# A change to a kernel

A Trainium2 kernel in raw Bass. Each change is traced through the code before it is run; then its result is given, and at the end why.

## The inputs

From the reference program:

~~~python
kernel_name = 'mk_recurrent_d2_jaxref_r8_8aaf3b'
~~~

The reference program's inputs, by name, type and shape:

~~~text
L0_attn_hidden: float32 [1, 2048, 128]
L0_attn_norm1_w: float32 [128]
L0_attn_norm2_w: float32 [128]
L0_attn_g_wq: float32 [128, 128]
L0_attn_g_kv_down: float32 [128, 32]
L0_attn_g_k_up: float32 [32, 32]
L0_attn_g_v_up: float32 [32, 32]
L0_attn_g_wo: float32 [128, 128]
L0_attn_l_wq: float32 [128, 128]
L0_attn_l_wk: float32 [128, 32]
L0_attn_l_wv: float32 [128, 32]
L0_attn_l_wo: float32 [128, 128]
L0_ffn_shared_up: float32 [1, 128, 512]
L0_ffn_shared_down: float32 [1, 512, 128]
L0_ffn_routed_up: float32 [8, 128, 512]
L0_ffn_routed_down: float32 [8, 512, 128]
L0_ffn_router_w: float32 [128, 8]
L1_attn_Uq: float32 [8, 16, 32]
L1_attn_Vq: float32 [8, 32, 16]
L1_attn_bq: float32 [8, 16]
L1_attn_Uk: float32 [8, 16, 32]
L1_attn_Vk: float32 [8, 32, 16]
L1_attn_bk: float32 [8, 16]
L1_attn_Uv: float32 [8, 16, 32]
L1_attn_Vv: float32 [8, 32, 16]
L1_attn_bv: float32 [8, 16]
L1_ffn_gate_w: float32 [8, 128]
L1_ffn_experts_gate_up: float32 [8, 352, 128]
L1_ffn_experts_down: float32 [8, 128, 176]
L1_ffn_shared_gate_w: float32 [352, 128]
L1_ffn_shared_up_w: float32 [352, 128]
L1_ffn_shared_down_w: float32 [128, 352]
L1_ffn_shared_expert_gate_w: float32 [1, 128]
~~~

## The kernel

This version passes the check below. Parts that the changes do not touch are left out, as marked.

~~~python
from contextlib import ExitStack
import concourse.bass as bass
from concourse import mybir
P = 128
T = 2048
GT = 512
TPG = GT // P
NG = T // GT
NT = T // P
HQ, HKV, HD = 16, 4, 8
HQK = HQ + HKV
H1, HD1 = 8, 16
# ... lines 13 to 21 left out
F0, FC0 = 512, 4
E0 = 8
I1 = 176
IR1 = I1 - P
UP_AT = 64
# ... lines 27 to 113 left out
class MoeSems:
    def __init__(self, sem, prefix):
        self.up = sem(prefix + "_up")
        self.hid = sem(prefix + "_hid")
        self.dn = sem(prefix + "_dn")
        self.acc = sem(prefix + "_acc")
class BlockSems:
    def __init__(self, sem, prefix):
# ... lines 122 to 127 left out
        self.up = sem(prefix + "_up")
        self.hid = sem(prefix + "_hid")
        self.dn = sem(prefix + "_dn")
# ... lines 131 to 139 left out
def build(nc, A):
    F32, BF, HF = mybir.dt.float32, mybir.dt.bfloat16, mybir.dt.float16
    ALU, ACT, AX = mybir.AluOpType, mybir.ActivationFunctionType, mybir.AxisListType
    ds = bass.ds
    V, S_, PE_, G_ = nc.vector, nc.scalar, nc.tensor, nc.gpsimd
    ctx = ExitStack()
    with ctx:
# ... lines 147 to 157 left out
        ring = sb("ring", [P, 4, 2 * GT])
# ... lines 159 to 175 left out
        wup = sb("wup", [P, 2, F0])
        wdn = sb("wdn", [P, 2, FC0, P])
        oT = sb("oT", [P, 2, GT])
# ... lines 179 to 181 left out
        aT_st = sb("aT_st", [P, GT])
        yT_st = sb("yT_st", [P, GT])
# ... lines 184 to 188 left out
        cen = ring[:, 2, 0:GT].rearrange("p (t n) -> p t n", t=TPG)
        sq_ln = ring[:, 2, GT:2 * GT].rearrange("p (t n) -> p t n", t=TPG)
# ... lines 191 to 196 left out
        pT = sb("pT", [P, 6, GT], BF)
# ... lines 198 to 206 left out
        zerob = sb("zerob", [P, GT], BF)
# ... lines 208 to 216 left out
        ps = ctx.enter_context(nc.psum_tensor("ps", [P, 8, 512], F32))
# ... lines 218 to 221 left out
        scr = nc.dram_tensor("parts_dram", (NG, P, 6, GT), BF, kind="Internal").ap()
# ... lines 223 to 225 left out
        lrV = ring[:, 0, 0:3 * 2 * P].rearrange("p (m c n) -> p m c n", m=3, c=2)
        tri_in, band_in = ring[:, 3, 0:P], ring[:, 3, P:P + LW]
        lrU = ring[:, 1, 0:3 * 2 * P].rearrange("p (m c n) -> p m c n", m=3, c=2)
# ... lines 229 to 236 left out
        M0, M1 = MoeSems(sem, "m0"), MoeSems(sem, "m1")
        MB, MC = BlockSems(sem, "mb"), BlockSems(sem, "mc")
        s_xzero, w0 = sem("s_xzero"), [sem("w0_%d" % i) for i in range(4)]
        mc_sg, wc = sem("mc_sg"), [sem("wc_%d" % i) for i in range(2)]
# ... lines 241 to 250 left out
        first = [(ident[:, :], A.ident), (kvdT[:, :], A.kvdT), (kvup[:, :], A.kvup),
                 (wqkv[:, 0, 0:P], A.g_wq), (normw[:, :], A.normw), (rw0[:, :], A.router0)]
        consts = [(cosT[:, :, :, :], A.cosT), (sinT[:, :, :, :], A.sinT), (tri_in, A.tri), (band_in, A.band),
                  (lrV, A.lrV), (lrU, A.lrU), (wqkv[:, 1, :], A.l_wqkv), (wo[:, 0, :], A.wo[:, 0, :]),
                  (rw1[:, :], A.router1), (bias1[:, :], A.bias1)]
        for m in range(4):
            for a in range(2):
                row = 64 * (m // 2) + 32 * a + 16 * (m % 2)
                consts.append((wo[32 * m + 16 * a:32 * m + 16 * a + 16, 1, :], A.wo[row:row + 16, 1, :]))
        ALL_FIRST, ALL_CONST = 16 * len(first), 16 * len(consts)
        def grp(buf, it):
            return buf[:, ds(TPG * it, TPG), :]
        def cols(it):
            return ds(GT * it, GT)
        S = PrepSems(sem, "p")
# ... lines 266 to 279 left out
        def q_slots(lo):
            return qparts.rearrange("p t a n -> p (t a n)").rearrange("p (r x) -> p r x", x=KS0)[:, :, 2 * lo * HD:]\
                .rearrange("p r (c d) -> p r c d", d=HD)[:, :, 0:2, :]
        def k_slots(lo):
            return kparts.rearrange("p t a n -> p (t a n)").rearrange("p (r c x) -> p r c x", c=8, x=2 * HD)\
                [:, :, :, lo * HD:(lo + 1) * HD]
# ... lines 286 to 289 left out
        def mean_square(link, src, stat, inv_n, eps, done):
            link(V.tensor_reduce(stat[0], src, AX.X, ALU.add))
            V.tensor_scalar(stat[1], stat[0], inv_n, eps, ALU.mult, ALU.add).then_inc(done, 1)
        def act_root(stat, done):
            S_.activation(stat[2], stat[1], ACT.Sqrt).then_inc(done, 1)
        def dve_centre(dve, link, src, keep=None):
# ... lines 296 to 299 left out
            link(V.tensor_scalar(st4[:, 1, :], st4[:, 0, :], -1.0 / P, None, ALU.mult))
            V.tensor_tensor(cen, src, over(st4[:, 1, :], P), ALU.add).then_inc(S.cen, 1)
        def dve_xn(dve, link, n, to):
# ... lines 303 to 305 left out
            V.tensor_tensor(to, cen, over(st4[:, 0, :], P), ALU.mult).then_inc(S.xn, 1)
        def pe_transpose(src, bank, done):
            for t in range(TPG):
                last = PE_.transpose(ps[:, bank, t * P:(t + 1) * P], src[:, t, :], ident[:, :])
            last.then_inc(done, 1)
# ... lines 311 to 313 left out
        def dve_prep0(dve, f, b, layer, beside=None):
# ... lines 315 to 317 left out
            if b is not None:
# ... lines 319 to 321 left out
                cs = cosT[:, layer, ds(TPG * b, TPG), :].unsqueeze(2)
                sn = sinT[:, layer, ds(TPG * b, TPG), :].unsqueeze(2)
                V.tensor_tensor(heads(ro), x, cs.broadcast_to(full), ALU.mult).then_inc(S.dch, 1)
                V.tensor_tensor(w[:, :, :, 0:HD:2], x[:, :, :, 1:HD:2], sn[:, :, :, 0:HD:2].broadcast_to(half),
                                ALU.mult).then_inc(S.dch, 1)
                link.k += 2
                link(V.tensor_tensor(w[:, :, :, 1:HD:2], x[:, :, :, 0:HD:2],
                                     sn[:, :, :, 1:HD:2].broadcast_to(half), ALU.mult))
# ... lines 330 to 340 left out
            if b is not None:
                dve.wait_ge(S.std3, nb + 1)
                link(V.reciprocal(st80[:, 0, :], st80[:, 2, :]))
                for rn, lo, hi in ((rn_q, 0, HQ), (rn_k, HQ, HQK)):
                    V.tensor_tensor(rn.rearrange("p (t h) d -> p t h d", t=TPG), heads(ro)[:, :, lo:hi, :],
                                    stat20(0)[:, :, lo:hi].unsqueeze(3).broadcast_to([P, TPG, hi - lo, HD]),
                                    ALU.mult).then_inc(S.rn, 1)
# ... lines 348 to 362 left out
            if f is not None:
                dve.wait_ge(S.std2, nf + 1)
                link(V.reciprocal(st4[:, 0, :], st4[:, 2, :]))
                V.tensor_tensor(y_st, grp(s_all, f) if layer else xn_st[:, :, :], over(st4[:, 0, :], P),
                                ALU.mult).then_inc(S.y, 1)
# ... lines 368 to 374 left out
        def act_prep0(act, f, b, layer, beside=None):
# ... lines 376 to 424 left out
            if f is not None:
                act.wait_ge(S.yT, nf + 1)
                S_.activation(yT_st[:, :], ps[:, 0, :], ACT.Copy, scale=normw[:, layer:layer + 1]).then_inc(S.yTc, 1)
# ... lines 428 to 434 left out
                S_.activation(v_all[:, ds(TPG * f, TPG), HKV * layer:HKV * (layer + 1), 0:HD],
                              qkv_st[:, :, NQK:NQKV].rearrange("p t (h d) -> p t h d", d=HD),
                              ACT.Copy).then_inc(S.vc, 1)
            if f is not None and layer == 0:
                act.wait_ge(S.lg, nf + 1)
                S_.activation(lg[:, ds(TPG * f, TPG), 0:E0],
# ... lines 441 to 444 left out
        def act_xnT(act, n, f):
            act.wait_ge(S.xnT, n + 1)
            S_.activation(aT_st[:, :], ps[:, 0, :], ACT.Copy).then_inc(S.xnTc, 1)
            act.wait_ge(S.xnTc, 2 * n + 1)
            S_.activation(xnT_all[:, cols(f)], aT_st[:, :], ACT.Copy).then_inc(S.xnTc, 1)
        def pe_split(src, half):
            for k in range(2):
                for t in range(TPG):
                    at = (QK_BANK + half) * 1024 + k * GT + t * P
                    last = PE_.transpose(ps_hf[:, at:at + P], src[:, t, 2 * half + k, :], identh[:, :])
            return last
        def pe_prep0(pe, f, b, layer, beside=None):
# ... lines 457 to 489 left out
            if f is not None and layer == 0:
                pe.wait_ge(S.xnTc, 2 * nf + 2)
                wait_past(pe, S.lgc, nf)
                for t in range(TPG):
                    at = 2 * NQKV + t * E0
                    last = PE_.matmul(ps[:, 1, at:at + E0], aT_st[:, t * P:(t + 1) * P], rw0[:, :],
                                      start=True, stop=True)
                last.then_inc(S.lg, 1)
            if f is not None:
                pe.wait_ge(S.yTc, nf + 1)
                for t in range(TPG):
                    last = PE_.matmul(ps[:, 1 + t // 2, (t % 2) * NQKV:(t % 2 + 1) * NQKV],
                                      yT_st[:, t * P:(t + 1) * P], wqkv[:, layer, :], start=True, stop=True)
# ... lines 503 to 510 left out
        DIAG = (((0, 0, GT, 0),), ((1, P, GT - P, 0), (3, 3 * P, P, GT - P)), ((2, 2 * P, 2 * P, 0),))
        def segments(g, block):
            kind, kb = block
            if kind is None:
                return ((kb, 0, GT, 0),)
            return tuple((TPG * g + i, q0, w, at) for i, q0, w, at in DIAG[kind])
        def wide(block):
            return 2 * P if block[0] == 2 else GT
# ... lines 519 to 523 left out
        def att0_score(pe, h, g, kv, block, u):
            if h >= 3:
                pe.wait_ge(AG.prob, h - 2)
            for kb, q0, w, at in segments(g, block):
                for j in range(2 * u, 2 * u + 2):
                    last = PE_.matmul(ps[:, 2 * (h % 3) + j % 2, at:at + w],
                                      k0s[0][KS0 * j:KS0 * (j + 1), kv, bass.ts(kb, P)],
                                      q0s[0][KS0 * j:KS0 * (j + 1), kv, g * GT + q0:(g + 1) * GT],
                                      start=True, stop=True, skip_group_check=True)
            last.then_inc(AG.score, 1)
        def att0_mask(dve, n, kind, w):
            for u in range(2):
                dve.wait_ge(AG.prob, 2 * n + u + 1)
                p = ring[:, 2 * (n % 2) + u, 0:2 * w].rearrange("p (h s q) -> p h s q", h=2, q=P)
                p = p[:, :, 0:4:3, :] if kind == 1 else p[:, :, 0:1, :]
                s = 2 if kind == 1 else 1
                V.tensor_tensor(p, p, tri[:, :].unsqueeze(1).unsqueeze(1).broadcast_to([P, 2, s, P]), ALU.mult)\
                    .then_inc(ag_msk, 1)
        def att0_pv(pe, n, g, kv, block, bank, first, last_set, masked=None):
# ... lines 543 to 547 left out
            for kb, q0, w, at in segments(g, block):
                for h in range(4):
                    x = (h % 2) * wd + at
                    last = PE_.matmul(ps[32 * h:32 * h + 32, bank, q0:GT], v_all[:, kb, kv, :],
                                      ring[:, 2 * par + h // 2, x:x + w],
# ... lines 553 to 563 left out
        def fin_transposes(pe, A_, c, bank):
# ... lines 565 to 567 left out
            for t in range(TPG):
                last = PE_.transpose(ps[:, bank, t * P:(t + 1) * P], oT[:, c % 2, t * P:(t + 1) * P], ident[:, :])
# ... lines 570 to 575 left out
        def dve_normalise(dve, A_, c, bank, g, col, hd):
# ... lines 577 to 582 left out
            V.tensor_tensor(
                o_all[:, TPG * g:TPG * (g + 1), col:col + 4 * hd].rearrange("p t (h d) -> p t h d", h=4),
                src[:, :, :, 0:hd], rden[:, :, :].unsqueeze(3).broadcast_to([P, TPG, 4, hd]),
                ALU.mult).then_inc(A_.o, 1)
# ... lines 587 to 589 left out
        def act_oT(act, n, bank=0):
            act.wait_ge(S.oT, n + 1)
            S_.activation(aT_st[:, :], ps[:, bank, :], ACT.Copy).then_inc(S.oTc, 1)
        def pe_oT(pe, n, it, bank=0):
            pe_transpose(o_all[:, TPG * it:TPG * (it + 1), :], bank, S.oT)
        def pe_oproj(pe, n, layer, bank):
            pe.wait_ge(S.oTc, n + 1)
            wait_past(pe, S.ores, n)
            for t in range(TPG):
                last = PE_.matmul(ps[:, bank, t * P:(t + 1) * P], aT_st[:, t * P:(t + 1) * P], wo[:, layer, :],
# ... lines 600 to 607 left out
        def loc_score(pe, t, m, w, first):
# ... lines 609 to 611 left out
            for a, b, kv, j in loc_heads(m):
                last = PE_.matmul(ps[:, 2 * (m % 2) + b, a * w:(a + 1) * w],
# ... lines 614 to 617 left out
        def loc_exp(act, t, m, w, late):
# ... lines 619 to 623 left out
            S_.activation(ring[:, m, 0:4 * w].rearrange("p (b q) -> p b q", b=2), ps[:, b:b + 2, 0:2 * w],
                          ACT.Exp, scale=EXP0).then_inc(AL.prob, 1)
        def loc_mask(dve, t, m, w):
            dve.wait_ge(AL.prob, 4 * t + m + 1)
            p = ring[:, m, 0:4 * w].rearrange("p (h q) -> p h q", h=4)
            V.tensor_tensor(p, p, band[:, 0:w].unsqueeze(1).broadcast_to([P, 4, w]), ALU.mult).then_inc(al_msk, 1)
        def loc_pv(pe, t, par, m, w, tile0):
            pe.wait_ge(al_msk, 4 * t + m + 1)
            for a, b, kv, j in loc_heads(m):
                ct, at = 2 * a + b, (2 * b + a) * w
                last = PE_.matmul(ps[32 * ct:32 * ct + 32, 4 + par, m * P:(m + 1) * P], v_all[:, t, HKV + kv, :],
                                  ring[:, m, at:at + P], start=(tile0 and m == 0), stop=True,
                                  skip_group_check=True)
            if w > P:
                if m == 0 and not tile0:
                    pe.wait_ge(AL.oT, t)
                for a, b, kv, j in loc_heads(m):
                    ct, at = 2 * a + b, (2 * b + a) * w
                    last = PE_.matmul(ps[32 * ct:32 * ct + 32, 5 - par, m * P:m * P + WIN], v_all[:, t, HKV + kv, :],
                                      ring[:, m, at + P:at + w], start=(m == 0), stop=True,
                                      skip_group_check=True)
            last.then_inc(AL.pv, 1)
        def loc_fin(pe, t, par):
            pe.wait_ge(AL.oT, t + 1)
            wait_past(pe, AL.o, t)
            for kv in range(HKV):
                last = PE_.transpose(ps[:, 6, kv * P:(kv + 1) * P], oT[:, par, kv * P:(kv + 1) * P], ident[:, :])
# ... lines 651 to 656 left out
        def loc_normalise(dve, t):
# ... lines 658 to 663 left out
            V.tensor_tensor(o_all[:, ds(t, 1), :].rearrange("p o (h d) -> p (o h) d", d=HD), src[:, :, 0:HD],
                            over(r, HD), ALU.mult).then_inc(AL.o, 1)
# ... lines 666 to 677 left out
        def route_probs(dve, R):
# ... lines 679 to 683 left out
            link(V.tensor_tensor(x, x, over(rs[:, 2, :], E0), ALU.mult))
# ... lines 685 to 691 left out
        def route_gates(dve, R, sig):
# ... lines 693 to 698 left out
            link(V.tensor_tensor(gates[:, :, 0:E0], lg[:, :, 0:E0], sel[:, :, :], ALU.mult))
# ... lines 700 to 710 left out
        def moe_down(pe, M, n, par, k, lhs, slot, first, midway=None):
            pe.wait_ge(M.hid, 2 * n + 2)
            if not first:
                pe.wait_ge(M.acc, n - 1)
            for t in range(TPG):
                for c in range(len(k)):
                    last = PE_.matmul(ps[:, 4 + par, t * P:(t + 1) * P], lhs(c, t),
                                      wdn[0:k[c], slot, c, :], start=(c == 0), stop=(c == len(k) - 1),
# ... lines 719 to 721 left out
            last.then_inc(M.dn, 1)
        def moe_add(dve, M, n, bank, g, gate, late):
            dve.wait_ge(M.dn, n + 1)
            if late:
                dve.wait_ge(M.acc, n)
            for t in range(TPG):
                a = acc[:, ds(TPG * g + t, 1), :].rearrange("p o d -> p (o d)")
# ... lines 729 to 731 left out
                else:
                    last = V.scalar_tensor_tensor(out=a, in0=y, scalar=gate(TPG * g + t), in1=a,
                                                  op0=ALU.mult, op1=ALU.add)
            last.then_inc(M.acc, 1)
        def hid0(par, c, lo, n):
            return ring[:, 2 * par + c // 2, (c % 2) * GT + lo:(c % 2) * GT + lo + n]
        def up_half(pe, n, g, u, slot):
            wait_past(pe, M0.hid, 2 * n + u)
            for c in (2 * u, 2 * u + 1):
                last = PE_.matmul(ps[:, 5 + c % 2, :], wup[:, slot, c * P:(c + 1) * P], xnT_all[:, cols(g)],
                                  start=True, stop=True)
            last.then_inc(M0.up, 1)
        def gelu_half(act, n, u, par, used):
            act.wait_ge(M0.up, 2 * n + u + 1)
            if u == 0:
                wait_past(act, M0.dn, used)
            S_.activation(ring[:, 2 * par + u, :], ps[:, 5:7, :].rearrange("p b n -> p (b n)"),
                          ACT.Gelu).then_inc(M0.hid, 1)
        def down_half(pe, n, par, slot, u):
            if u == 0:
                pe.wait_ge(M0.hid, 2 * n + 2)
                wait_past(pe, M0.acc, n)
            for t in (2 * u, 2 * u + 1):
                for c in range(FC0):
                    last = PE_.matmul(ps[:, 7, t * P:(t + 1) * P], hid0(par, c, t * P, P), wdn[:, slot, c, :],
                                      start=(c == 0), stop=(c == FC0 - 1), skip_group_check=True)
            if u:
                last.then_inc(M0.dn, 1)
# ... lines 760 to 782 left out
        def pe_rank(pe, R, B, bank=7):
# ... lines 784 to 786 left out
            flat = sel[:, :, :].rearrange("p t e -> p (t e)")
            PE_.matmul(ps[:, bank, 0:P], tri[:, :], flat, start=True, stop=False, skip_group_check=True)
            for s in range(1, NT):
                PE_.matmul(ps[:, bank, s * E0:P], ones[:, :], flat[:, 0:P - s * E0], start=False, stop=(s == NT - 1),
                           skip_group_check=True)
            for t in range(NT):
                PE_.matmul(ps[:, bank, P:P + E0], ones[:, :], sel[:, t, :], start=(t == 0), stop=(t == NT - 1),
                           skip_group_check=True)
            PE_.matmul(ps[:, bank, 2 * P:3 * P], ones[:, :], tri[:, :], start=True, stop=True,
                       skip_group_check=True).then_inc(B.rank, 1)
        SLOT_AT = (0, 6, 11, 15, 20, 24, 30)
        def dve_slots(dve, R, B, steps, part, bank=7):
# ... lines 799 to 809 left out
            if part == 0:
# ... lines 811 to 814 left out
                link(V.tensor_scalar(thr, nat[:, 0:NT], -1.0, float(P), ALU.add, ALU.mult))
# ... lines 816 to 818 left out
            if part == 1:
                link(V.tensor_tensor(tri8, nat[:, 0:E0].unsqueeze(2).broadcast_to(e8),
                                     nat[:, 0:E0].unsqueeze(1).broadcast_to(e8), ALU.is_ge))
                link(V.tensor_tensor(tri8, tri8, nb.unsqueeze(1).broadcast_to(e8), ALU.mult))
                link(V.tensor_reduce(cum, tri8, AX.X, ALU.add))
                link(V.tensor_tensor(base, cum, nb, ALU.subtract))
                link(V.tensor_scalar(base, base, float(P), -1.0, ALU.mult, ALU.add))
            if part == 2:
                link(V.tensor_tensor(sl, sl, base.unsqueeze(1).broadcast_to(te), ALU.add))
                link(V.tensor_tensor(w, sl, sel[:, :, :], ALU.mult))
                link(V.tensor_reduce(s2, w, AX.X, ALU.max))
                link(V.tensor_scalar(w, sl, -BIG, None, ALU.add))
            if part == 3:
                link(V.tensor_tensor(w, w, sel[:, :, :], ALU.mult))
# ... lines 833 to 843 left out
            if part == 5:
                for k, s in enumerate((s1, s2)):
                    link(V.tensor_tensor(w, sl, s.unsqueeze(2).broadcast_to(te), ALU.is_equal))
                    link(V.tensor_tensor(w, w, gates[:, :, 0:E0], ALU.mult))
                    link(V.tensor_reduce(g12[:, k, :], w, AX.X, ALU.add))
            assert link.k == SLOT_AT[part + 1] - SLOT_AT[part]
        def wup_at(n):
            s = n % 4
            return wup[:, s, :] if s < 2 else ring[:, s, 0:F0]
        def wdn_at(n):
            s = n % 4
            return wdn[:, s, :, :] if s < 2 else ring[:, s, F0:2 * F0].rearrange("p (c n) -> p c n", c=FC0)
        def hid_at(n):
            return ring[:, n % 2, 0:F0]
        def block_pe(pe, m):
            if m < NB0:
                pe.wait_ge(MB.x[m % 4], 16 * (m // 4 + 1))
                if m >= 2:
                    pe.wait_ge(MB.hid, m - 1)
                PE_.transpose(ps[:, 5 + m % 2, 0:P], xs[:, m % 4, :], ident[:, :]).then_inc(MB.xT, 1)
            if 1 <= m <= NB0:
# ... lines 865 to 867 left out
                for c in range(FC0):
                    last = PE_.matmul(ps[:, 5 + n % 2, c * P:(c + 1) * P], wup_at(n)[:, c * P:(c + 1) * P],
                                      xsT[:, n % 2, :], start=True, stop=True, skip_group_check=True)
                last.then_inc(MB.up, 1)
            if m >= 2:
                n = m - 2
                pe.wait_ge(MB.hid, n + 1)
                if n:
                    pe.wait_ge(MB.yc, n)
                for c in range(FC0):
                    last = PE_.matmul(ps[:, 7, 0:P], hid_at(n)[:, c * P:(c + 1) * P], wdn_at(n)[:, c, :],
                                      start=(c == 0), stop=(c == FC0 - 1), skip_group_check=True)
                last.then_inc(MB.dn, 1)
        def block_act(act, m):
            if m < NB0:
                act.wait_ge(MB.xT, m + 1)
                if m >= 2:
                    act.wait_ge(MB.up, m - 1)
# ... lines 886 to 889 left out
            act.wait_ge(MB.up, n + 1)
            if n >= 2:
                act.wait_ge(MB.dn, n - 1)
            S_.activation(hid_at(n), ps[:, 5 + n % 2, :], ACT.Gelu).then_inc(MB.hid, 1)
        def block_y(dve, n):
            dve.wait_ge(MB.dn, n + 1)
# ... lines 896 to 920 left out
        def routed_sp(sp):
# ... lines 922 to 925 left out
            def weights(n):
                if n < 2:
                    sp.wait_ge(M0.dn, NG)
                elif n < 4:
                    sp.wait_ge(AG.pv, N_SETS)
                else:
                    sp.wait_ge(MB.dn, n - 3)
                e = sp.value_load(eblk[0:1, n:n + 1], min_val=0, max_val=E0 - 1)
                sp.dma_start(wup_at(n), A.up0[ds(e + 1, 1)].rearrange("o d f -> (o d) f")).then_inc(w0[n % 4], 16)
                sp.dma_start(wdn_at(n), A.dn0[ds(e + 1, 1)].rearrange("o f c d -> (o f) c d"))\
# ... lines 936 to 951 left out
        def dve_gathered(dve, half):
            dve.wait_ge(MB.gat, 16 * NT * (half + 1))
            dve.wait_ge(M0.acc, NG)
            for k in range(2):
                for t in range(half * NT // 2, (half + 1) * NT // 2):
                    V.scalar_tensor_tensor(out=acc[:, t, :], in0=gather_slot(t, k), scalar=g12[:, k, t:t + 1],
                                           in1=acc[:, t, :], op0=ALU.mult, op1=ALU.add).then_inc(MB.add, 1)
                if k == 0:
                    dve.wait_ge(MB.add, NT * half + NT // 2)
        def up1(pe, n, g, slot, first, beside):
            for c in range(3):
                if not first:
                    if c != 1:
                        pe.wait_ge(m1_act, 2 * n - 1 + c // 2)
                    if c:
                        pe.wait_ge(M1.hid, 2 * n - 2 + c)
                m = (P, P, UP_AT + IR1)[c]
                last = PE_.matmul(ps[0:m, c, :], wup[:, slot, c * P:c * P + m],
                                  xnT_all[:, g * GT:(g + 1) * GT], start=True, stop=True)
                if c:
                    last.then_inc(M1.up, 1)
                beside()
        def silu1(act, n, par, late):
            act.wait_ge(M1.up, 2 * n + 1)
            if late:
                act.wait_ge(M1.hid, 2 * n - 2)
            S_.activation(ring[:, 2 * par, 0:GT], ps[:, 0, :], ACT.Silu).then_inc(m1_act, 1)
            act.wait_ge(M1.up, 2 * n + 2)
            S_.activation(ring[UP_AT:UP_AT + IR1, 2 * par, GT:2 * GT], ps[0:IR1, 2, :], ACT.Silu).then_inc(m1_act, 1)
        def mult1(dve, n, par, late):
            if late:
                dve.wait_ge(M1.dn, n - 1)
            for c, (lo, hi) in enumerate(((0, P), (UP_AT, UP_AT + IR1))):
                dve.wait_ge(m1_act, 2 * n + 1 + c)
                dve.wait_ge(M1.up, 2 * n + 1 + c)
                V.tensor_tensor(ring[lo:hi, 2 * par + 1, c * GT:(c + 1) * GT],
                                ring[lo:hi, 2 * par, c * GT:(c + 1) * GT], ps[lo:hi, 1 + c, :],
                                ALU.mult).then_inc(M1.hid, 1)
        def down1(pe, n, par, slot, first, midway=None):
            moe_down(pe, M1, n, par, (P, UP_AT + IR1),
                     lambda c, t: ring[0:(P, UP_AT + IR1)[c], 2 * par + 1, c * GT + t * P:c * GT + (t + 1) * P],
                     slot, first, midway)
        NU1 = 2 * NG
        NKB = NT
        ROW = 8 * 16
        def where1(u):
            return 4 * (u // NG), GT * (u % NG)
        def max_bank(t, kc, spare):
            if spare is None:
                return 6 + kc % 2, 2
            i = 4 * (t % 2) + kc
            return (6, 7, 6, 7, spare, 6, 7, spare)[i], (3, 3, 2, 2, 5, 3, 3, 3)[i]
        def max_product(pe, u, hd, t, kc, spare=None):
            h0, q0 = where1(u)
            bank, ago = max_bank(t, kc, spare)
            pe.wait_ge(MX.mxr, 64 * u + 16 * hd + 4 * t + kc + 3 - ago)
            PE_.matmul(ps[:, bank, :],
                       q1s[0:KS1, ds(hd + h0, 1), q0 + P * t:q0 + P * (t + 1)].rearrange("p o q -> p (o q)"),
                       k1s[0:KS1, ds(hd + h0, 1), kc * GT:(kc + 1) * GT].rearrange("p o q -> p (o q)"),
                       start=True, stop=True).then_inc(MX.mx, 1)
        def max_reduce(dve, u, hd, t, spare=None):
            m0 = 64 * u + 16 * hd + 4 * t
            for kc in range(NG):
                dve.wait_ge(MX.mx, m0 + kc + 1)
                V.tensor_reduce(mxp[:, u % 2, ds(4 * hd + t, 1), kc:kc + 1],
                                ps[:, max_bank(t, kc, spare)[0], :].unsqueeze(1), AX.X, ALU.max).then_inc(MX.mxr, 1)
        def max_early_pe(pe, p):
            max_product(pe, p // 64, p % 64 // 16, p % 16 // 4, p % 4)
        def max_early_dve(dve, p):
            dve.wait_ge(MX.mx, p + 1)
            V.tensor_reduce(mxp[:, p // 64, p % 64 // 4:p % 64 // 4 + 1, p % 4:p % 4 + 1],
                            ps[:, 6 + p % 2, :].unsqueeze(1), AX.X, ALU.max).then_inc(MX.mxr, 1)
        def max_tail_dve(dve, u):
            dve.wait_ge(MX.mxr, 64 * u + 66)
            if u:
                dve.wait_ge(MX.mnT, u)
            V.tensor_reduce(mneg[:, 0, :], mxp[:, u % 2, :, :], AX.X, ALU.max).then_inc(MX.mn, 1)
            dve.wait_ge(MX.mn, 4 * u + 1)
            V.tensor_scalar(mneg[:, 1, :], mneg[:, 0, :], -1.0, None, ALU.mult).then_inc(MX.mn, 1)
            dve.wait_ge(MX.mn, 4 * u + 2)
            V.tensor_copy(mparts[:, 0, :], mneg[:, 1, :]).then_inc(MX.mn, 1)
            dve.wait_ge(MX.mn, 4 * u + 3)
            V.tensor_tensor(mparts[:, 1, :], mneg[:, 1, :], mparts[:, 0, :], ALU.subtract).then_inc(MX.mn, 1)
        def max_tail_pe(pe, u, bank):
            pe.wait_ge(MX.mn, 4 * u + 4)
            PE_.transpose(ps_bf[0:32, bank * 1024:bank * 1024 + P], mparts[:, :, :].rearrange("p a m -> p (a m)"),
                          identb[:, :]).then_inc(MX.mnT, 1)
        def max_tail_act(act, u, bank):
            act.wait_ge(MX.mnT, u + 1)
            if u:
                act.wait_ge(MX.row, ROW * u)
            S_.activation(mT[:, :], ps_bf[0:32, bank * 1024:bank * 1024 + P], ACT.Copy).then_inc(MX.mnTc, 1)
        def max_tail_sp(sp, u):
            h0, q0 = where1(u)
            sp.wait_ge(MX.mnTc, u + 1)
            for a in range(2):
                for h in range(4):
                    sp.dma_start(q1s[KS1 + a:KS1 + a + 1, h0 + h, q0:q0 + GT],
                                 mT[16 * a + 4 * h:16 * a + 4 * h + 4, :]).then_inc(MX.row, 16)
        def att1_score(pe, n, u, kb, w, first=False):
            h0, q0 = where1(u)
            if not first:
                pe.wait_ge(AB.prob, 2 * n + w - 1)
            for h in (2 * w, 2 * w + 1):
                last = PE_.matmul(ps[:, h, :], k1s[0:KM1, h0 + h, ds(P * kb, P)],
                                  q1s[0:KM1, h0 + h, q0:q0 + GT], start=True, stop=True)
            last.then_inc(AB.score, 1)
        def att1_exp(act, n, par, late):
            for w in range(2):
                act.wait_ge(AB.score, 2 * n + w + 1)
                if late:
                    act.wait_ge(AB.pv, n - 1)
                S_.activation(ring[:, 2 * par + w, :], ps[:, 2 * w:2 * w + 2, :].rearrange("p b n -> p (b n)"),
                              ACT.Exp, scale=float(HD1) ** -0.5).then_inc(AB.prob, 1)
        def att1_pv(pe, n, par, bank, w):
            pe.wait_ge(AB.prob, 2 * n + w + 1)
            h0, _ = where1(n // NKB)
            for h in (2 * w, 2 * w + 1):
                last = PE_.matmul(ps[32 * h:32 * h + 32, bank, :], v_all[:, n % NKB, h0 + h, :],
                                  ring[:, 2 * par + w, (h % 2) * GT:(h % 2 + 1) * GT],
# ... lines 1072 to 1078 stand in the diff
        qkv_flat = qkv_st[:, :, :].rearrange("p t n -> p (t n)")
        sq_flat = sq[:, :, :].rearrange("p t n -> p (t n)")
        def early(m):
# ... lines 1082 to 1097 stand in the diff
            def maxima(n):
                while n and k[0] < at.stop:
                    max_early_pe(pe, k[0])
                    k[0] += 1
                    n -= 1
            if m < NB0:
                pe.wait_ge(MC.x[m % 4], 16 * (m // 4 + 1))
                if m >= 3:
                    pe.wait_ge(MC.hid, m - 2)
                PE_.transpose(ps[:, m % 3, 0:P], xs[:, m % 4, :], ident[:, :]).then_inc(MC.xT, 1)
            maxima(1)
            if m >= 3:
                i = m - 3
# ... lines 1111 to 1127 stand in the diff
        def b1_act(act, m):
            if m < NB0:
                act.wait_ge(MC.xT, m + 1)
                if m >= 2:
                    act.wait_ge(MC.up, m - 1)
                S_.activation(xsT[:, m % 2, :], ps[:, m % 3, 0:P], ACT.Copy).then_inc(MC.xTc, 1)
            if m >= 3:
                i = m - 3
                act.wait_ge(MC.dn, i + 1)
                if i >= 4:
                    act.wait_ge(MC.ys[i % 4], 16 * (i // 4))
                S_.activation(ys[:, i % 4, :], ps[:, 3 + i % 2, 0:P], ACT.Copy).then_inc(MC.yc, 1)
# ... lines 1140 to 1155 stand in the diff
            if i >= 4:
                sp.wait_ge(MC.xT, i - 3)
            sp.dma_start(xs[:, i % 4, :], xs_dram[i * P:(i + 1) * P, :]).then_inc(MC.x[i % 4], 16)
        def b1_weights(sp, i):
            if i >= NB0:
                return
            if i in (2, 3):
# ... lines 1163 to 1180 stand in the diff
        def gather1(t, k):
            s = 2 * (t % (NT // 2)) + k
            return xnT_all[:, s * P:(s + 1) * P] if t < NT // 2 else s_all[:, s, :]
        def dve_gathered1(dve):
            dve.wait_ge(MC.gat, 16 * 2 * NT)
            dve.wait_ge(M1.acc, 2 * NG)
            for k in range(2):
                for t in range(NT):
                    V.scalar_tensor_tensor(out=acc[:, t, :], in0=gather1(t, k), scalar=g12[:, k, t:t + 1],
                                           in1=acc[:, t, :], op0=ALU.mult, op1=ALU.add).then_inc(MC.add, 1)
                if k == 0:
                    dve.wait_ge(MC.add, NT)
        def att1_clear(pe, bank):
            for h in range(4):
                PE_.matmul(ps[32 * h:32 * h + 32, bank, :], zerob[:, 0:32], zerob[:, :], start=True, stop=False,
                           skip_group_check=True)
        B1 = (1, 2, 3, 4)
        BP = 5
        def act_prep1(act, f, b):
            if b is not None:
                act.wait_ge(S.qkvc, 2 * (2 * NG + b) + 2)
                wait_past(act, S.pT, b)
                S_.activation(parts1[:, :, 0, :], qkv_st[:, :, 0:2 * P], ACT.Copy).then_inc(S.h, 1)
                act.wait_ge(S.r1, b + 1)
                S_.activation(parts1[:, :, 1, :], res1, ACT.Copy).then_inc(S.m, 1)
            if f is not None:
                n = NG + f
                act.wait_ge(S.cen, n + 1)
                S_.activation(sq_ln, cen, ACT.Square).then_inc(S.sq, 1)
                act.wait_ge(S.var, n + 1)
                act_root(STAT4, S.std)
            if b is not None:
                S_.activation(v_all[:, ds(TPG * b, TPG), :, 0:HD1],
                              qkv_st[:, :, 2 * P:3 * P].rearrange("p t (h d) -> p t h d", d=HD1),
                              ACT.Copy).then_inc(S.vc, 1)
            if f is not None:
                act_xnT(act, n, f)
            if b is not None:
                act.wait_ge(S.pT, b + 1)
                wait_past(act, S.scr, 32 * b)
                for half in range(2):
                    S_.activation(pT[:, 3 * half:3 * half + 3, :].rearrange("p a n -> p (a n)"),
                                  ps_bf[:, BP * 1024 + 3 * GT * half:BP * 1024 + 3 * GT * (half + 1)],
                                  ACT.Copy).then_inc(S.pTc, 1)
            if f is not None:
                act.wait_ge(S.lg, n + 1)
                S_.activation(lg[:, ds(TPG * f, TPG), :],
                              ps[:, 0, 0:TPG * (E0 + 1)].rearrange("p (t e) -> p t e", t=TPG),
                              ACT.Copy).then_inc(S.lgc, 1)
        def pe_prep1(pe, f, b):
            if b is not None:
                pe.wait_ge(S.l, b + 1)
                wait_past(pe, S.pTc, 2 * b)
                for half in range(2):
                    for a in range(3):
                        for t in range(TPG):
                            at = BP * 1024 + (3 * half + a) * GT + t * P
                            last = PE_.transpose(ps_bf[:, at:at + P], parts1[:, t, a, half * P:(half + 1) * P],
                                                 identb[:, :])
                last.then_inc(S.pT, 1)
            if f is not None:
                n = NG + f
                pe.wait_ge(S.xn, n + 1)
                pe.wait_ge(S.lgc, n)
                pe_transpose(s_all[:, TPG * f:TPG * (f + 1), :], 0, S.xnT)
                pe.wait_ge(S.xnTc, 2 * n + 1)
                pe.wait_ge(S.qkvc, 2 * (n + NG))
                for t in range(TPG):
                    last = PE_.matmul(ps[:, B1[t], 0:3 * P], aT_st[:, t * P:(t + 1) * P], wl1[:, :],
                                      start=True, stop=True)
                    if t % 2:
                        last.then_inc(S.qkv, 1)
                for t in range(TPG):
                    last = PE_.matmul(ps[:, 0, t * (E0 + 1):(t + 1) * (E0 + 1)], aT_st[:, t * P:(t + 1) * P],
                                      rw1[:, :], start=True, stop=True)
                last.then_inc(S.lg, 1)
        def dve_prep1(dve, f, b):
            link = Chain(dve, S.dch, NG * (KF0[0] + KF0[1] + 2 * KB0) + (0 if f is None else f) * KF1)
            if f is not None:
                n = NG + f
                link(V.tensor_tensor(cen, grp(s_all, f), grp(acc, f), ALU.mult))
# ... lines 1262 to 1284 left out
        def load(sp, w, slot, up_src, dn_src, k, c, n_up):
            sp.dma_start(wup[:, slot, 0:n_up], up_src.rearrange("o d f -> (o d) f")).then_inc(w[slot], 16)
            sp.dma_start(wdn[0:k, slot, 0:c, :], dn_src.rearrange("o f c d -> (o f) c d")).then_inc(w[slot], 16)
        def sp_tail(sp):
            routed_sp(sp)
            def load1(x, slot):
                load(sp, w1, slot, A.up1[ds(x, 1)], A.dn1[ds(x, 1)], P, 2, 2 * P + UP_AT + IR1)
            sp.wait_ge(MB.dn, NB0)
            load1(E0, 0)
            load1(E0 + 1, 1)
            with sp.Fori(0, NG) as it:
                sp.wait_ge(AL.o, NT)
                sp.wait_ge(S.pTc, 2 * it + 2)
                for half in range(2):
                    sp.dma_start(scr[ds(it, 1), :, 3 * half:3 * half + 3, :].rearrange("o p a t -> p (o a) t"),
                                 pT[:, 3 * half:3 * half + 3, :]).then_inc(S.scr, 16)
                sp.wait_ge(S.scr, 32 * it + 32)
                for r, (a, b) in enumerate(PRODUCTS1):
                    for dst, part in ((q1s, a), (k1s, 3 + b)):
                        sp.dma_start(dst[r * HD1:(r + 1) * HD1, :, cols(it)],
                                     scr[ds(it, 1), :, part, :].rearrange("o (h d) t -> d (o h) t", d=HD1))\
                            .then_inc(s_stk1, 16)
            sp.wait_ge(MC.slot, 1)
            b1_weights(sp, 0)
            b1_weights(sp, 1)
            sp.wait_ge(MC.scat, 16 * 2 * NT)
# ... lines 1311 to 1322 left out
            with sp.Fori(0, NG) as it:
                sp.wait_ge(s_y, it + 1)
                sp.dma_start(A.out[cols(it), :].rearrange("(t p) d -> p t d", p=P),
                             grp(x_all, it)).then_inc(s_out, 16)
            sp.wait_ge(s_out, 16 * NG)
        def pool_tail(pool):
# ... lines 1329 to 1333 left out
            for par in range(2):
                G_.memset(ring[0:UP_AT, 2 * par + 1, GT:2 * GT], 0.0).then_inc(s_zero, 1)
# ... lines 1336 to 1341 left out
        def act_tail(act):
# ... lines 1343 to 1345 left out
            act.wait_ge(MB.dn, NB0)
# ... lines 1347 to 1356 left out
            S_.activation(acc[:, :, :], acc[:, :, :], ACT.Silu).then_inc(s_silu, 1)
# ... lines 1358 to 1368 left out
            act.wait_ge(M1.dn, 2 * NG)
            for u in range(NU1):
# ... lines 1371 to 1377 left out
                if u == 3:
                    act.wait_ge(MC.add, 2 * NT)
                    S_.activation(acc[:, :, :], acc[:, :, :], ACT.Silu).then_inc(s_silu, 1)
# ... lines 1381 to 1389 left out
        def pe_tail(pe):
# ... lines 1391 to 1394 left out
            pe.wait_ge(MB.hid, NB0)
# ... lines 1396 to 1427 left out
            for k in range(2 * NG):
                e, g = k // NG, k % NG
                if k == 1:
                    pe_rank(pe, R1, MC, 3)
# ... lines 1432 to 1438 left out
                up1(pe, k, g, e, k == 0, beside)
# ... lines 1440 to 1444 left out
            pe.wait_ge(M1.acc, 2 * NG)
            pe.wait_ge(M1.hid, 2 * 2 * NG)
# ... lines 1447 to 1451 left out
            pe.wait_ge(MC.yc, NB0)
            pe.wait_ge(MC.hid, NB0)
# ... lines 1454 to 1505 left out
        def dve_tail(dve):
# ... lines 1507 to 1531 left out
            for k in range(2 * NG):
# ... lines 1533 to 1535 left out
                if 1 <= k <= 3:
                    dve_slots(dve, R1, MC, R1_STEPS, 2 * k - 2, 3)
                    dve_slots(dve, R1, MC, R1_STEPS, 2 * k - 1, 3)
                for p in range(SHARED_MAX * k + 3, SHARED_MAX * (k + 1)):
                    max_early_dve(dve, p)
                if k:
                    moe_add(dve, M1, k - 1, 4 + (k - 1) % 2, (k - 1) % NG, gate1, k > 1)
            moe_add(dve, M1, 2 * NG - 1, 5, NG - 1, gate1, True)
# ... lines 1544 to 1552 left out
            def finish(u):
# ... lines 1554 to 1562 left out
                V.tensor_tensor(xn_st[:, :, :], grp(o_all, g), grp(acc, g), ALU.mult).then_inc(s_prod, 1)
# ... lines 1564 to 1585 left out
        def _(sp):
            def load_x(g, done):
                sp.dma_start(x_all[:, TPG * g:TPG * (g + 1), :],
                             A.x[GT * g:GT * (g + 1), :].rearrange("(t p) d -> p t d", p=P)).then_inc(done, 16)
# ... lines 1590 to 1596 left out
            sp.dma_start(wup[:, 1, :], A.up0[0:1].rearrange("o d f -> (o d) f")).then_inc(s_w0, 16)
            sp.dma_start(wdn[:, 1, :, :], A.dn0[0:1].rearrange("o f c d -> (o f) c d")).then_inc(s_w0, 16)
# ... lines 1599 to 1603 left out
        def _(pool):
# ... lines 1605 to 1629 left out
            pool.wait_ge(MC.slot, 1)
            pool.wait_ge(S.xn, 2 * NG)
            for t in range(NT):
                for k in range(2):
                    G_.indirect_dma_start(xs_dram, bass.IndirectOffsetOnAxis(ap=idx[:, k, t:t + 1], axis=0),
                                          s_all[:, t, :], None).then_inc(MC.scat, 16)
            pool.wait_ge(MC.scat, 16 * 2 * NT)
            for i in range(4):
                pool.wait_ge(MC.ys[i], 16 * ((NB0 - i + 3) // 4))
            for t in range(NT):
                for k in range(2):
                    G_.indirect_dma_start(gather1(t, k), None, ys_dram,
                                          bass.IndirectOffsetOnAxis(ap=idx[:, k, t:t + 1], axis=0))\
                        .then_inc(MC.gat, 16)
        @block.scalar
        def _(act):
# ... lines 1646 to 1658 left out
            act.wait_ge(M0.dn, NG)
            def exps(n, u, par, w, late):
# ... lines 1661 to 1663 left out
                S_.activation(ring[:, 2 * par + u, 0:2 * w].rearrange("p (h q) -> p h q", h=2),
                              ps[:, 2 * ((2 * n + u) % 3):2 * ((2 * n + u) % 3) + 2, 0:w], ACT.Exp,
                              scale=EXP0).then_inc(AG.prob, 1)
            for c, g, kv, n0 in plan0():
                if c == ROUTE + 1:
                    route_act(act, R0, False)
                for x, block in enumerate(blocks0(g)):
# ... lines 1671 to 1674 left out
        def _(pe):
            pe.wait_ge(s_first, ALL_FIRST)
            PE_.matmul(ps[:, 5, 0:2 * HKV * HD], kvdT[:, :], kvup[:, :], start=True, stop=True).then_inc(s_fold, 1)
            pe.wait_ge(s_foldc, 1)
            pe.wait_ge(s_ident, 2)
            def step(f, b):
                if isinstance(b, int) and b == 0:
                    pe.wait_ge(s_const, ALL_CONST)
                    for m in range(3):
                        for c in range(2):
                            last = PE_.matmul(ps[:, 4, m * P:(m + 1) * P], lrV[:, m, c, :], lrU[:, m, c, :],
# ... lines 1686 to 1691 left out
            pe.wait_ge(M0.hid, 2 * NG)
# ... lines 1693 to 1701 left out
            for c, g, kv, n0 in units:
                blocks = blocks0(g)
                for x, block in enumerate(blocks):
# ... lines 1705 to 1721 left out
        def _(dve):
# ... lines 1723 to 1732 left out
            for c, g, kv, n0 in plan0():
                for x, block in enumerate(blocks0(g)):
# ... lines 1735 to 1753 left out
def _arrays(i):
# ... lines 1755 to 1758 left out
    for n, base in enumerate((1000000.0, 10000.0)):
# ... lines 1760 to 1775 left out
    g1 = np.concatenate([gu[:, :I1], sg.reshape(2, I1, P)])
    u1 = np.concatenate([gu[:, I1:], su.reshape(2, I1, P)])
    gap = np.zeros((E1, UP_AT - IR1, P), np.float32)
    up1 = np.concatenate([g1[:, :P], u1[:, :P], g1[:, P:], gap, u1[:, P:]], axis=1).transpose(0, 2, 1)
    dn1 = np.concatenate([f["L1_ffn_experts_down"], sd.reshape(P, 2, I1).transpose(1, 0, 2)])
    dn1 = dn1.transpose(0, 2, 1)
    short = np.zeros((E1, P, P), np.float32)
    short[:, UP_AT:UP_AT + IR1] = dn1[:, P:]
    dn1 = np.stack([dn1[:, :P], short], axis=2)
    dn0 = np.concatenate([f["L0_ffn_shared_down"], f["L0_ffn_routed_down"]])
    a = dict(
# ... lines 1787 to 1802 left out
        up1=up1, dn1=dn1,
    )
    return {k: np.ascontiguousarray(v) for k, v in a.items()}
class Arrays:
    def __init__(self, a):
        self.band, self.bias1, self.cosT, self.dn0 = (
            a[x] for x in ("band", "bias1", "cosT", "dn0"))
        self.dn1, self.g_wq, self.ident, self.kvdT = (
            a[x] for x in ("dn1", "g_wq", "ident", "kvdT"))
# ... lines 1812 to 1815 left out
        self.tri, self.up0, self.up1, self.wo = (
            a[x] for x in ("tri", "up0", "up1", "wo"))
        self.x = a["x"]
def kernel(**inputs):
# ... lines 1820 to 1823 left out
    A = Arrays({name[3:]: nc.dram_tensor(name, a.shape, mybir.dt.from_np(a.dtype), kind="ExternalInput").ap()
                for name, a in arrays.items()})
    A.out = nc.dram_tensor("out_x", (T, P), mybir.dt.float32, kind="ExternalOutput").ap()
    build(nc, A)
    r = run_bass_kernel_spmd(nc, [arrays], core_ids=[0])
    return r.results[0]["out_x"].reshape(1, T, P)
~~~

## The check

Each version is built for the chip and then run in the instruction-level simulator with its race detector on. The run must end, and the outputs must be finite and agree with the reference within bounds. A version can fail by a data race, a semaphore race, a deadlock, NaN or inf, wrong values, a read of memory that it has not written, or a refusal by the build. The simulator fills memory that was never written with NaN and refuses most reads of bytes that still belong to an earlier tile.

## Change 1, to the kernel above

~~~diff
--- before.py
+++ after.py
@@ -1072,7 +1072,6 @@
                                   start=False, stop=True, skip_group_check=True)
             if w:
                 last.then_inc(AB.pv, 1)
-        E88 = I1 // 2
         SHARED_MAX = 5
         M_SHARED = 2 * NG * SHARED_MAX
         N_STEP1 = NB0 + 3
@@ -1082,16 +1081,16 @@
             n = 2 * 64 - M_SHARED
             return range(M_SHARED + n * m // N_STEP1, M_SHARED + n * (m + 1) // N_STEP1)
         TAIL_AT = 18
+        N_UP1 = 2 * P + UP_AT + IR1
         def w1_at(i):
             s = i % 4
             if s >= 2:
-                return wup[:, s - 2, 0:2 * I1], (wdn[:, s - 2, 0, :], wdn[:, s - 2, 1, :])
-            flat = sq_flat if s == 0 else qkv_flat[:, 2 * F0 // 2:]
-            return flat[:, 0:2 * I1], (flat[:, 2 * I1:2 * I1 + P], flat[:, 2 * I1 + P:2 * I1 + 2 * P])
-        def sg_at(i):
-            return qkv_flat[0:E88, 2 * P * (i % 2):2 * P * (i % 2 + 1)]
-        def h_at(i):
-            return (aT_st, yT_st)[i // 2 % 2][0:E88, 2 * P * (i % 2):2 * P * (i % 2 + 1)]
+                return wup[:, s - 2, 0:N_UP1], wdn[:, s - 2, 0:2, :]
+            flat = sq_flat if s == 0 else qkv_flat
+            return flat[:, 0:N_UP1], flat[:, N_UP1:N_UP1 + 2 * P].rearrange("p (c d) -> p c d", c=2)
+        def cell(i, x, lo, hi):
+            at = GT * x + P * (i // 2 % 2)
+            return lambda h: ring[lo:hi, 2 * (i % 2) + h, at:at + P]
         def b1_pe(pe, m):
             at = early(m)
             k = [at.start]
@@ -1111,17 +1110,17 @@
                 pe.wait_ge(MC.hid, i + 1)
                 if i >= 2:
                     pe.wait_ge(MC.yc, i - 1)
-                for c in range(2):
-                    last = PE_.matmul(ps[:, 3 + i % 2, 0:P], h_at(i)[:, c * P:(c + 1) * P], w1_at(i)[1][c][0:E88, :],
+                for c, k_rows in enumerate((P, UP_AT + IR1)):
+                    last = PE_.matmul(ps[:, 3 + i % 2, 0:P], cell(i, c, 0, k_rows)(1), w1_at(i)[1][0:k_rows, c, :],
                                       start=(c == 0), stop=(c == 1), skip_group_check=True)
                 last.then_inc(MC.dn, 1)
             maxima(1)
             if 1 <= m <= NB0:
                 i = m - 1
                 pe.wait_ge(MC.xTc, i + 1)
-                pe.wait_ge(wc[i % 2], 16 * 7 * (i // 2 + 1))
-                for c in range(4):
-                    last = PE_.matmul(ps[0:E88, i % 3, c * P:(c + 1) * P], w1_at(i)[0][:, c * E88:(c + 1) * E88],
+                pe.wait_ge(wc[i % 2], 16 * 2 * (i // 2 + 1))
+                for c, rows in enumerate((P, P, UP_AT + IR1)):
+                    last = PE_.matmul(ps[0:rows, i % 3, (c + 1) * P:(c + 2) * P], w1_at(i)[0][:, c * P:c * P + rows],
                                       xsT[:, i % 2, :], start=True, stop=True, skip_group_check=True)
                 last.then_inc(MC.up, 1)
             maxima(9)
@@ -1140,16 +1139,20 @@
             if 1 <= m <= NB0:
                 i = m - 1
                 act.wait_ge(MC.up, i + 1)
-                if i >= 2:
-                    act.wait_ge(MC.hid, i - 1)
-                S_.activation(sg_at(i), ps[0:E88, i % 3, 0:2 * P], ACT.Silu).then_inc(mc_sg, 1)
+                act.wait_ge(MC.hid, i - 3) if i >= 4 else act.wait_ge(M1.hid, 2 * 2 * NG)
+                S_.activation(cell(i, 0, 0, P)(0), ps[:, i % 3, P:2 * P], ACT.Silu).then_inc(mc_sg, 1)
+                S_.activation(cell(i, 1, UP_AT, UP_AT + IR1)(0), ps[0:IR1, i % 3, 3 * P:4 * P],
+                              ACT.Silu).then_inc(mc_sg, 1)
         def b1_dve(dve, m):
             if 1 <= m <= NB0:
                 i = m - 1
-                dve.wait_ge(mc_sg, i + 1)
-                if i >= 4:
-                    dve.wait_ge(MC.dn, i - 3)
-                V.tensor_tensor(h_at(i), sg_at(i), ps[0:E88, i % 3, 2 * P:4 * P], ALU.mult).then_inc(MC.hid, 1)
+                dve.wait_ge(MC.dn, i - 3) if i >= 4 else dve.wait_ge(M1.dn, 2 * NG)
+                dve.wait_ge(mc_sg, 2 * i + 1)
+                V.tensor_tensor(cell(i, 0, 0, P)(1), cell(i, 0, 0, P)(0), ps[:, i % 3, 2 * P:3 * P], ALU.mult)
+                dve.wait_ge(mc_sg, 2 * i + 2)
+                lo, hi = UP_AT, UP_AT + IR1
+                V.tensor_tensor(cell(i, 1, lo, hi)(1), cell(i, 1, lo, hi)(0), ps[lo:hi, i % 3, 3 * P:4 * P],
+                                ALU.mult).then_inc(MC.hid, 1)
         def b1_fetch(sp, i):
             if i >= NB0:
                 return
@@ -1163,18 +1166,13 @@
                 sp.wait_ge(M1.dn, 2 * NG)
             elif i >= 4:
                 sp.wait_ge(MC.dn, i - 3)
-            w, (d0, d1) = w1_at(i)
+            w, d = w1_at(i)
             done = wc[i % 2]
             if i >= 2:
-                sp.wait_ge(done, 16 * 7 * (i // 2))
+                sp.wait_ge(done, 16 * 2 * (i // 2))
             e = sp.value_load(eblk[0:1, i:i + 1], min_val=0, max_val=E0 - 1)
-            up = A.up1[ds(e, 1)].rearrange("o d f -> (o d) f")
-            for to, at, n in ((0, 0, P), (P, 2 * P, IR1), (I1, P, P), (I1 + P, 2 * P + UP_AT, IR1)):
-                sp.dma_start(w[:, to:to + n], up[:, at:at + n]).then_inc(done, 16)
-            dn = A.dn1[ds(e, 1)].rearrange("o f c d -> (o f) c d")
-            sp.dma_start(d0[0:E88, :], dn[0:E88, 0, :]).then_inc(done, 16)
-            sp.dma_start(d1[0:P - E88, :], dn[E88:P, 0, :]).then_inc(done, 16)
-            sp.dma_start(d1[P - E88:E88, :], dn[UP_AT:UP_AT + IR1, 1, :]).then_inc(done, 16)
+            sp.dma_start(w, A.up1[ds(e, 1)].rearrange("o d f -> (o d) f")).then_inc(done, 16)
+            sp.dma_start(d, A.dn1[ds(e, 1)].rearrange("o f c d -> (o f) c d")).then_inc(done, 16)
         def b1_store(sp, i):
             sp.wait_ge(MC.yc, i + 1)
             sp.dma_start(ys_dram[i * P:(i + 1) * P, :], ys[:, i % 4, :]).then_inc(MC.ys[i % 4], 16)
~~~

### Trace

1. Hunks in order.
 - E88 goes.
 - N_UP1 = 256+64+48 = 368 enters. `w1_at` returns 368 up columns and a [P,2,128] down view in sq_flat, qkv_flat (now from column 0) or wup/wdn. `cell` in `ring` replaces `sg_at` and `h_at`.
 - `b1_pe`: down matmuls on K = 128 and 112. Three up matmuls go into bank i%3, columns 128:512. The wc count becomes 32 a block.
 - `b1_act`: two Silus, two mc_sg increments, new waits.
 - `b1_dve`: two multiplies, MC.hid only on the second.
 - `b1_weights`: two DMAs instead of seven.

2. Does the weight layout fit the new slices? `up1` concatenates g 128, u 128, g rest 48, gap 16, u rest 48, which is 368. The matmuls take columns 0:128, 128:256 and 256:368, so bank i%3 holds g in 128:256, u in 256:384, and in 384:512 g rest on rows 0:48 with u rest on rows 64:112. The Silus read `P:2 * P` and `ps[0:IR1, ..., 3P:4P]`. The multiplies read `2 * P:3 * P` and rows 64:112 of the last chunk. The values line up. `dn1` is stacked as (E, P, 2, P), with rows 64:112 of chunk 1 filled, so the down DMA shape [128,2,128] matches.

3. Do the weight slots have room? qkv_st is sliced to 3*P over four tiles, so its flat width is at least 1536 against 624 needed. wup gives 512 for 368. sq's declaration is left out. The old code used 608 columns of it and the new uses 624, so the printed lines do not settle that growth. The qkv_flat part below 512 is now written by SP after MC.slot, where formerly ACT wrote it. The scratch definitions of `dve_slots` are left out, so no claim follows.

4. Cells: i=0 takes ring planes 0/1 at columns 0 and 512; i=1 planes 2/3; i=2 planes 0/1 at 128 and 640; i=3 planes 2/3 at 128 and 640; i=4 repeats i=0. For i=4 ACT waits `MC.hid, i - 3` = 1, so block 0's second multiply is finished and its Silu cells are free. DVE waits `MC.dn, i - 3` = 1, so block 0's hidden cells are free. For i<4 ACT waits M1.hid 16, the total of eight shared passes at two each, and DVE waits M1.dn 8. Both are reached before block work. The last block, NB0-1, follows the middle pattern.

5. Who writes rows 0:64 of the second hidden chunk, read by `cell(i, 1, 0, 112)(1)`? The pool memset covers `ring[0:UP_AT, 2 * par + 1, GT:2 * GT]` for both parities, and columns 512:768 of planes 1 and 3 lie inside it. mult1 writes only rows 64:112 of that half, so zeros remain, and the down weights on those rows are zero too. This closes on the memset and `down1`'s earlier use of the same rows.

6. Semaphores: block i=0 brings wc[0] to 32, and PE waits 32. i=2 first waits 32, then brings it to 64, and PE waits 64. mc_sg is 2i+1 after the first Silu and 2i+2 after the second, as DVE waits. MC.hid counts one a block, as its waiters expect. Slot reuse for i>=4 follows MC.dn i-3.

7. Is the first multiply's write covered, with no increment on it? DVE takes instructions in order, and the Trainium skill (PSUM page) calls the VectorE queue strict FIFO, though that alone is an issue statement. `moe_add` likewise increments only on its last of four, and PE overwrites the bank on that count, so this check accepts the form. The multiplies write different rows and columns, and neither reads the other.

8. Is any bank overwritten early? Transpose m lands in bank m%3, columns 0:128, after MC.hid m-2, which means block m-3's last multiply is over. The up matmuls of i wait on xTc i+1, so ACT's copy out of that bank has ended. PE writes are ordered against both readers.

9. Operand rules: ACT moves ps rows 0:48 to ring rows 64:112, the shape `silu1` uses. The second multiply starts all operands at partition 64, with one PSUM input. Matmuls with 112 output rows occur in `up1`. All are legal.

10. Can ACT and DVE read one bank at once? ACT issues Silu A from `ps[:, i % 3, P:2 * P]` and then Silu B from `ps[0:IR1, i % 3, 3 * P:4 * P]`, with no wait between. DVE waits only `mc_sg, 2 * i + 1`, which Silu A raises, and then reads `ps[:, i % 3, 2 * P:3 * P]`. At i=0 both sit in bank 0: ACT on partitions 0:48 (quadrants 0 and 1), DVE on all 128. Nothing orders Silu B against the first multiply. The wait for 2i+2 stands only in front of the second. The old code had one Silu and one multiply behind it, so no such pair existed. In the shared path the analogous pair uses different banks: `mult1` reads bank 1 while `silu1` reads bank 2.

11. Would this overlap in time? At i=0 DVE has already waited for M1.dn 8 ahead of mc_sg 1, so Silu A's increment frees it just as ACT moves on to Silu B. The pair can recur for each block, with banks 0, 1, 2 in turn. The Trainium skill's PSUM page says a ScalarE read with a VectorE read on one bank and quadrant raises a collision even on disjoint columns, and returns wrong data.

12. Deadlock: ACT at i=4 waits hid 1, which comes from DVE at i=0. DVE at i=4 waits dn 1, made by PE at m=3. PE at m=4 waits hid 2, produced by DVE at i=1. No cycle shows.

13. Weighing: layout, cells and counts close on quoted lines. The unordered same-bank reads of step 10 remain and recur in each block. The unseen size of sq and the scratch placement are secondary. The forecast is a PSUM bank conflict between Silu B and the first multiply; the doubt is whether a read-with-read pair is reported.

Verdict before the run: it fails with a data race (chance of passing: 42 in 100).

### Result

The version failed with a data race.

~~~text
PsumBankConflict: PSUM bank conflict (core 0): DVE READ(ps) and the earlier Activation READ(ps) both use PSUM bank 0, partitions 0-31, and nothing orders them: the earlier instruction is Activation instruction #654 and engine DVE is only synchronized with Activation instructions through #653.
Prior Instruction I-4327 : ACT Activation out=[dt.float32@sb_ring_set+262656:[[4096, 48], [1, 128]]] in=[dt.float32@ps_set+384:[[4096, 48], [1, 128]], 0, 1, 0] func=ActivationFunctionType.Silu  update:S[mc_sg]++1
Current Instruction I-14648 : DVE TensorTensor wait:S[mc_sg]>=1 out=[dt.float32@sb_ring_set+1024:[[4096, 128], [1, 128]]] in=[dt.float32@sb_ring_set:[[4096, 128], [1, 128]], dt.float32@ps_set+256:[[4096, 128], [1, 128]]] op=AluOpType.mult 
~~~

## Trying a fix

Step 10 found this: ACT #654 is Silu B, reading ps_set+384 on 48 partitions; DVE is synchronized through #653, Silu A, by S[mc_sg]>=1, and reads ps_set+256, both in bank 0. The first multiply must also wait for Silu B, count 2i+2.

~~~diff
--- before.py
+++ after.py
@@ -1148,7 +1148,6 @@
                 i = m - 1
                 dve.wait_ge(MC.dn, i - 3) if i >= 4 else dve.wait_ge(M1.dn, 2 * NG)
-                dve.wait_ge(mc_sg, 2 * i + 1)
+                dve.wait_ge(mc_sg, 2 * i + 2)
                 V.tensor_tensor(cell(i, 0, 0, P)(1), cell(i, 0, 0, P)(0), ps[:, i % 3, 2 * P:3 * P], ALU.mult)
-                dve.wait_ge(mc_sg, 2 * i + 2)
                 lo, hi = UP_AT, UP_AT + IR1
                 V.tensor_tensor(cell(i, 1, lo, hi)(1), cell(i, 1, lo, hi)(0), ps[lo:hi, i % 3, 3 * P:4 * P],
~~~

With `mc_sg` at 2i+2 both Silus of block i have finished, so neither multiply shares bank i%3 with ACT. Block i+1 uses another bank, and ACT never waits for the first multiply before Silu B, so no cycle arises. The remaining risks are the left-out declaration of sq, the `dve_slots` scratch that SP may overwrite through qkv_flat, and the first multiply's missing increment. They leave moderate doubt. Chance of passing: 80 in 100.

The patched version passed the check.

The run confirms that making the first multiply wait for both Silus removes the reported conflict and uncovers no further fault in the simulator; the patched version was not run on a chip. The patch cures the fault and keeps the new weight layout, the cells and both Silus. It gives up the overlap of the first multiply with Silu B, which is the very overlap that the shared bank forbids.

## Why change 1 failed

Two engines may not read one PSUM bank and quadrant at the same time, even at disjoint columns. The PSUM page of the Trainium skill has a ScalarE read with a VectorE read there raise `PSUM_COLLISION` and mostly return wrong data, so a chip would be harmed if the two reads overlap; whether they do on a chip is not run. Before the change each block had one Silu, and its one multiply waited for it.

The trace in hindsight. Step 10 decided it, and step 11 placed it at i=0, as the message does. Step 7 is false in "The multiplies write different rows and columns": the first writes rows 0:128, which include the second's 64:112, so only the columns, 0:128 against 512:640, keep them apart at i=0. Its conclusion of no overlap stands. Step 13's doubt whether a read-with-read pair is reported is settled: it is. Step 3 left sq's size and the `dve_slots` scratch open because those lines are left out; the patched version keeps both layouts and passes, which settles them for this check. The trace named no second fault, and the run showed none.

To carry over. When one ScalarE instruction is split into two that read the same PSUM bank and quadrant, check that every VectorE access to that bank and quadrant is ordered before or after each of the two, even if its data needs only the first. Here the patch made the first multiply wait for the second Silu's increment.
